# Start-up reordering: split load of the last recurrent weight block, first-step gate matmuls split into two signalled parts, and input products for the third step pair moved earlier

A Trainium2 kernel in raw Bass, reviewed for correctness before it was run.

## The reference

~~~python
import numpy as np
import jax
import jax.numpy as jnp
def _softmax(x, axis=-1):
    return jax.nn.softmax(x, axis=axis)
def _gelu(x):
    return jax.nn.gelu(x, approximate=True)
def _silu(x):
    return jax.nn.silu(x)
def _sigmoid(x):
    return jax.nn.sigmoid(x)
def _layernorm(x, axis=-1, eps=1e-05):
    m = jnp.mean(x, axis=axis, keepdims=True)
    v = jnp.var(x, axis=axis, keepdims=True)
    return (x - m) / jnp.sqrt(v + eps)
def _scatter_add(tgt, idx, src, axis=0):
    return tgt.at[idx].add(src)
def _segment_sum(src, seg, n):
    return jax.ops.segment_sum(src, seg, n)
kernel_name = 'mk_cond_resid_d2_seqx_r4_ea204d'
def setup_inputs(seed: int=0):
    np.random.seed(seed)
    _w = jnp.asarray
    def _rec_inputs():
        import jax
        import jax.numpy as jnp
        _rk = jax.random.key(seed)
        x = -0.000125 + 0.9999 * jax.random.normal(jax.random.fold_in(_rk, 1), (16, 256, 512), jnp.float32)
        _lenS = 256 - jax.random.randint(jax.random.fold_in(_rk, 7), (16,), 0, max(1, 256 // 4) + 1, jnp.int32)
        _lenS2 = 256 - jax.random.randint(jax.random.fold_in(_rk, 8), (16,), 0, max(1, 256 // 4) + 1, jnp.int32)
        cond_2048 = 0.000782532 + 0.100527 * jax.random.normal(jax.random.fold_in(_rk, 11), (16, 512), jnp.float32)
        return (x, cond_2048)
    x, cond_2048 = _rec_inputs()
    def _L0_cond_setup():
        import jax, jax.numpy as jnp
        import numpy as np
        key = jax.random.key(seed)
        k1, k2 = jax.random.split(key)
        B, T, C, K = (4, 1024, 512, 4)
        x = jax.random.normal(k1, (B, T, C), dtype=jnp.float32)
        w = jax.random.normal(k2, (K, 1, C), dtype=jnp.float32) * 0.1
        return {'x': x, 'w': w}
    _L0_cond_all = _L0_cond_setup()
    _L0_cond_in = {k: v for k, v in _L0_cond_all.items() if k in ()}
    del _L0_cond_all
    def _L1_cond_setup():
        import jax, jax.numpy as jnp
        import numpy as np
        B, T, D = (16, 128, 512)
        key = jax.random.key(seed)
        k0, k1, k2, k3 = jax.random.split(key, 4)
        scale = 1.0 / np.sqrt(D)
        return {'initial_state': jax.random.normal(k0, (B, D), jnp.float32), 'inputs': jax.random.normal(k1, (B, T, D), jnp.float32), 'W_ih': jax.random.normal(k2, (D, 3 * D), jnp.float32) * scale, 'W_hh': jax.random.normal(k3, (D, 3 * D), jnp.float32) * scale, 'b_ih': jnp.zeros((3 * D,), jnp.float32), 'b_hh': jnp.zeros((3 * D,), jnp.float32)}
    _L1_cond_all = _L1_cond_setup()
    _L1_cond_in = {k: v for k, v in _L1_cond_all.items() if k in ('W_ih', 'W_hh', 'b_ih', 'b_hh')}
    del _L1_cond_all
    return {'x': x, 'cond_2048': cond_2048, 'L1_cond_W_ih': _L1_cond_in['W_ih'], 'L1_cond_W_hh': _L1_cond_in['W_hh'], 'L1_cond_b_ih': _L1_cond_in['b_ih'], 'L1_cond_b_hh': _L1_cond_in['b_hh']}
def reference(x, cond_2048, L1_cond_W_ih, L1_cond_W_hh, L1_cond_b_ih, L1_cond_b_hh):
    import jax
    import jax.numpy as jnp
    def _L0_cond_ref(x, w):
        import jax, jax.numpy as jnp
        import numpy as np
        K = w.shape[0]
        C = x.shape[-1]
        y = jax.lax.conv_general_dilated(x, w, window_strides=(1,), padding=[(K - 1, 0)], dimension_numbers=('NHC', 'HIO', 'NHC'), feature_group_count=C)
        return y
    def _L1_cond_ref(initial_state, inputs, W_ih, W_hh, b_ih, b_hh):
        import jax, jax.numpy as jnp
        import numpy as np
        B, T, D = (16, 128, 512)
        def cell(h, x):
            gi = x @ W_ih + b_ih
            gh = h @ W_hh + b_hh
            i_r, i_z, i_n = jnp.split(gi, 3, axis=-1)
            h_r, h_z, h_n = jnp.split(gh, 3, axis=-1)
            r = jax.nn.sigmoid(i_r + h_r)
            z = jax.nn.sigmoid(i_z + h_z)
            n = jnp.tanh(i_n + r * h_n)
            h_new = (1.0 - z) * n + z * h
            return (h_new, h_new)
        xs = jnp.swapaxes(inputs, 0, 1)
        _, hs = jax.lax.scan(cell, initial_state, xs)
        return jnp.swapaxes(hs, 0, 1)
    x = x + _L0_cond_ref(x, cond_2048[:, None, :])
    x = x + _L1_cond_ref(cond_2048, x, L1_cond_W_ih, L1_cond_W_hh, L1_cond_b_ih, L1_cond_b_hh)
    return x
_drawn_inputs = setup_inputs
def setup_inputs(seed=0):
    import zlib
    import numpy as np
    out = dict(_drawn_inputs(seed))
    spreads = {'L1_cond_b_ih': (0.0, 0.1), 'L1_cond_b_hh': (0.0, 0.1)}
    factors = {}
    for name, (base, spread) in spreads.items():
        noise = np.random.default_rng([zlib.crc32(name.encode()), seed]).standard_normal(out[name].shape)
        drawn = base * np.exp(spread * noise) if base else spread * noise
        out[name] = jnp.asarray(drawn.astype(out[name].dtype))
    for name, factor in factors.items():
        out[name] = (out[name] * factor).astype(out[name].dtype)
    return out
~~~

## The kernel before

This version passed the check below.

~~~python
import concourse.bass as bass
from concourse import mybir
from contextlib import ExitStack
F32 = mybir.dt.float32
BF16 = mybir.dt.bfloat16
ALU = mybir.AluOpType
ACT = mybir.ActivationFunctionType
P = 128
J, C, D = 4, 4, 32
B, T, F = 16, 256, 512
K = 16
CB = C * B
H = 2
CH = C // H
HB = CH * B
G = 2 * CH
TB = 16
NB = T // TB
BANDED = range(1, C)
NQ = P // G
W2 = 2 * TB
LONG = [(a, min(a + W2, T)) for a in range(W2 + TB, T, W2)]
KEEP = 144
LAP = K - 1 + W2
QT = 4
NT = TB // QT
TAPS = 3 * K
FEW = 4
WARM = 6
LATE = 18
IDLE = {1: 4, 2: 2}
M2 = T // 2
RZ, IN, END = CH * D, 3 * CH * D, 4 * CH * D
Q = 3
STORES = [(n * TB, (n + 1) * TB) for n in range(NB - 1)] + [(T - 16, T - 8), (T - 8, T - 2), (T - 2, T)]
def build(nc, x, cond, w_ih, w_hh, b_ih, b_hh, out):
    assert J * D == P
    ctx = ExitStack()
    with ctx:
        def sb(name, shape, dt=F32):
            return ctx.enter_context(nc.sbuf_tensor(name, shape, dt))
        def pb(name, n=512):
            return ctx.enter_context(nc.psum_tensor(name, [P, n], F32))
        def sem(name):
            return ctx.enter_context(nc.semaphore(name))
        def halves(name):
            return [sem(f"{name}{f}") for f in range(H)]
        x1 = sb("x1", [P, C, KEEP * B])
        xs = sb("xs", [P, C, TB * B])
        xw = {c: sb(f"xw{c}", [P, NQ, 2, B]) for c in BANDED}
        tz = {c: sb(f"tz{c}", [P, NQ, G * K]) for c in BANDED}
        xb = [sb(f"xb{k}", [P, C, LAP * B]) for k in range(2)]
        cpad = sb("cpad", [P, C, TAPS])
        eye = sb("eye", [P, P])
        wih = sb("wih", [P, C, 3 * C, P])
        whh = sb("whh", [P, C, 4 * F])
        cnd = sb("cnd", [P, C, B])
        bih = sb("bih", [P, 3 * C])
        bhh = sb("bhh", [P, 3 * C])
        bcol = sb("bcol", [P, H, 4, CH])
        bc = sb("bc", [P, H, END])
        pre = sb("pre", [P, B])
        zeros = sb("zeros", [P, 512], BF16)
        gt = sb("gt", [P, H, G, D])
        gn = sb("gn", [P, 2, 2, H, CH, B, 2])
        rz = sb("rz", [P, H, 2, HB, 2])
        an = sb("an", [P, H, HB, 2])
        zcp = sb("zcp", [P, H, 2 * CH, B, 2])
        nzh = sb("nzh", [P, H, 2 * CH, B, 2])
        hp = sb("hp", [P, 2, 2 * C + 1, B, 2])
        pg = [[pb(f"pg{q}{f}") for f in range(H)] for q in range(Q)]
        pcv = [pb(f"pcv{q}") for q in range(2)]
        scratch = nc.dram_tensor("taps", (P, C, TAPS), F32)
        s_cnd = sem("s_cnd")
        s_small = sem("s_small")
        s_xs = sem("s_xs")
        s_wih = [sem(f"s_wih{c}") for c in range(C)]
        s_whh = [sem(f"s_whh{c}") for c in range(C)]
        s_whn = sem("s_whn")
        s_xw = {c: sem(f"s_xw{c}") for c in BANDED}
        s_xe = sem("s_xe")
        s_early = sem("s_early")
        s_xb = [[sem(f"s_xb{k}{c}") for c in range(C)] for k in range(len(LONG))]
        s_scr = sem("s_scr")
        s_tz = {c: sem(f"s_tz{c}") for c in BANDED}
        s_out = [sem(f"s_out{k}") for k in range(len(STORES))]
        s_zero = sem("s_zero")
        s_clear = sem("s_clear")
        s_cp = sem("s_cp")
        s_band = sem("s_band")
        s_bits = sem("s_bits")
        s_bcol = sem("s_bcol")
        s_bc = sem("s_bc")
        s_first = sem("s_first")
        s_eye = sem("s_eye")
        s_dg = sem("s_dg")
        s_c3 = sem("s_c3")
        s_ev = sem("s_ev")
        s_long = sem("s_long")
        s_cv = sem("s_cv")
        s_x1 = sem("s_x1")
        s_seed = halves("s_seed")
        s_gi = halves("s_gi")
        s_tin = halves("s_tin")
        s_gh = halves("s_gh")
        s_trz = halves("s_trz")
        s_tn = halves("s_tn")
        s_rz = halves("s_rz")
        s_zc = halves("s_zc")
        s_zh = halves("s_zh")
        s_an = halves("s_an")
        s_n = halves("s_n")
        s_h = halves("s_h")
        s_o = sem("s_o")
        block = ctx.enter_context(nc.Block())
        def h_of(t, c):
            return hp[:, (t + 1) % 2, 1:, :, 1].rearrange("p (c u) b -> p u c b", u=2)[:, 0, c]
        def diagonal(lag):
            return xb[0][:, :, :].rearrange("p c n -> p (c n)")[:, lag * P:(lag + 1) * P]
        def chunks(a):
            return a.rearrange("p (c b) -> p c b", b=B)
        def x1_of(c, a, b):
            return x1[:, c, a % KEEP * B:(a % KEEP + b - a) * B]
        def window(k):
            return xb[k % 2]
        def share(total, steps, t):
            a, b = steps
            return range(total * min(max(t - a, 0), b - a) // (b - a), total * min(max(t + 1 - a, 0), b - a) // (b - a))
        ROUNDS = {1: 4, 2: 6, 3: 8}
        TURNED = {1: (5, 7), 2: (7, 9), 3: (9, 12)}
        EARLY = (1, 12)
        SPANS = [(a - W2 - 4, a - 4) for a, _ in LONG]
        BAND = {1: 0, 2: 2, 3: 4}
        WINDOWS = {1: (1, 3), 2: (3, 5), 3: (5, 7)}
        PIECES = 4
        FIRST = [(lag, c) for lag in range(FEW) for c in range(C - 1)]
        REST = [(lag, c) for lag in range(K) for c in range(C - 1)]
        EVERY = [(lag, c) for c in range(C) for lag in range(K)]
        def arriving(k, c):
            at = SPANS[k][0] + W2 // C * c
            return (at - 3, at - 1) if k == c == 0 else (at - 6, at - 2)
        @block.sync
        def _(sp):
            def band(c, g):
                if c == BANDED[0] and g == 0:
                    sp.wait_ge(s_scr, 16)
                    sp.wait_ge(s_band, len(BANDED))
                sp.dma_start(tz[c][W2 * g:W2 * (g + 1), :, g * K:(g + 1) * K],
                             bass.AP(scratch, (g * C + c) * TAPS, [[1, W2], [G * C * TAPS, NQ], [1, K]])
                             ).then_inc(s_tz[c], 16)
            def load(c, q):
                i, g = divmod(q, G)
                sp.dma_start(xw[c][W2 * g:W2 * (g + 1), :, i, :],
                             x[:, c, TB * i * B:(TB * i + W2) * B].rearrange("(p e) (w b) -> e w p b", e=G, b=B)[g]
                             ).then_inc(s_xw[c], 16)
            def load_long(k, c, i):
                a, b = LONG[k]
                if i == c == k == 0:
                    sp.wait_ge(s_c3, 1)
                if i == c == 0 and k == 1:
                    sp.wait_ge(s_early, K)
                if i == 0 and k >= 2:
                    sp.wait_ge(s_long, len(EVERY) * (k - 2) + K * (c + 1))
                n = (K - 1 + b - a) * B
                at, to = n * i // PIECES, n * (i + 1) // PIECES
                first = (a - K + 1) * B
                sp.dma_start(window(k)[:, c, at:to], x[:, c, first + at:first + to]).then_inc(s_xb[k][c], 16)
            def store(k, c):
                a, b = STORES[k]
                sp.wait_ge(s_o, b)
                sp.dma_start(out[:, c, a * B:b * B], x1_of(c, a, b)).then_inc(s_out[k], 16)
            sp.dma_start(cnd[:, :, :], cond).then_inc(s_cnd, 16)
            sp.dma_start(xs[:, :, :], x[:, :, 0:TB * B]).then_inc(s_xs, 16)
            for c in range(C):
                sp.dma_start(wih[:, c, :, :], w_ih[:, c, :, :]).then_inc(s_wih[c], 16)
            for c in range(C):
                sp.dma_start(whh[:, c, F:], w_hh[:, c, :]).then_inc(s_whh[c], 16)
            for c in range(C):
                sp.wait_ge(s_whh[c], 16)
            sp.dma_start(xb[1][:, 0, :], x[:, 0, B:(W2 + TB) * B]).then_inc(s_xe, 16)
            for t in range(T):
                sp.wait_ge(s_h[0], t + 1)
                for c in BANDED:
                    if t == BAND[c]:
                        for g in range(G):
                            band(c, g)
                    for q in share(2 * G, WINDOWS[c], t):
                        load(c, q)
                for k in range(len(LONG)):
                    for c in range(C):
                        for i in share(PIECES, arriving(k, c), t):
                            load_long(k, c, i)
                for k, (a, b) in enumerate(STORES[:NB - 1]):
                    for c in share(C, (b, b + C), t):
                        store(k, c)
                for k, (a, b) in enumerate(STORES[NB - 1:-1], NB - 1):
                    if b == t:
                        sp.wait_ge(s_o, b)
                        sp.dma_start(out[:, :, a * B:b * B], x1_of(slice(None), a, b)).then_inc(s_out[k], 16)
            a, b = STORES[-1]
            sp.wait_ge(s_o, b)
            sp.dma_start(out[:, :, a * B:b * B], x1_of(slice(None), a, b)).then_inc(s_out[len(STORES) - 1], 16)
            for k in range(len(STORES)):
                sp.wait_ge(s_out[k], 16 * (C if k < NB - 1 else 1))
        @block.gpsimd
        def _(pool):
            pool.memset(cpad[:, :, :], 0.0).then_inc(s_cp, 1)
            pool.memset(eye[:, :], 1.0).then_inc(s_eye, 1)
            pool.wait_ge(s_eye, 1)
            pool.affine_select(eye[:, :], eye[:, :], [[-1, P]], ALU.is_equal, 0.0, base=0,
                               channel_multiplier=1).then_inc(s_eye, 1)
            pool.wait_ge(s_cnd, 16)
            pool.wait_ge(s_cp, 1)
            pool.tensor_copy(cpad[:, :, K:2 * K], cnd[:, :, :]).then_inc(s_cp, 1)
            pool.wait_ge(s_cp, 2)
            pool.tensor_scalar(cpad[:, :, 2 * K - 1:2 * K], cpad[:, :, 2 * K - 1:2 * K], 1.0, None,
                               ALU.add).then_inc(s_cp, 1)
            pool.memset(an[:, :, :, :], 0.0).then_inc(s_zero, 1)
            pool.memset(rz[:, :, :, :, :], 0.0).then_inc(s_zero, 1)
            pool.memset(zcp[:, :, :, :, :], 0.0).then_inc(s_zero, 1)
            pool.memset(nzh[:, :, :, :, :], 0.0).then_inc(s_zero, 1)
            pool.wait_ge(s_bc, H)
            for c in BANDED:
                pool.memset(tz[c][:, :, :], 0.0).then_inc(s_band, 1)
            def add_out(t):
                for f in range(H):
                    pool.wait_ge(s_h[f], t + 2)
                o = x1_of(slice(None), t, t + 1)
                pool.tensor_tensor(o, o, h_of(t, slice(None)), ALU.add).then_inc(s_o, 1)
            for t in range(T):
                for f in range(H):
                    pool.wait_ge(s_rz[f], t + 1)
                    pool.wait_ge(s_h[f], t + 1)
                    pool.tensor_tensor(nzh[:, f, ::2, :, 1], chunks(rz[:, f, 1, :, 1]),
                                       h_of(t - 1, slice(f * CH, (f + 1) * CH)),
                                       ALU.mult).then_inc(s_zh[f], 1)
                    if f == 0 and t:
                        add_out(t - 1)
            add_out(T - 1)
        @block.tensor
        def _(pe):
            def product(m, f, c):
                if m < 2 and f == 0:
                    pe.wait_ge(s_wih[c], 16)
                if m < 2 and c < C - 1:
                    pe.wait_ge(s_first, len(FIRST))
                if c == 0:
                    pe.wait_ge(s_seed[f], m + 1)
                    if FEW <= 2 * m < TB:
                        pe.wait_ge(s_first, len(FIRST) + len(REST))
                    elif TB <= 2 * m < LONG[0][0]:
                        pe.wait_ge(s_x1, NT * len(BANDED))
                        pe.wait_ge(s_early, K)
                    elif 2 * m >= LONG[0][0]:
                        pe.wait_ge(s_long, len(EVERY) * sum(a <= 2 * m for a, _ in LONG))
                for j in range(J):
                    i = pe.matmul(pg[m % Q][f][D * j:D * (j + 1), RZ:END], x1_of(c, 2 * m, 2 * m + 2),
                                  wih[:, c, :, :].rearrange("p (g k) (j d) -> p j g k d", g=3, j=J)
                                  [:, j, :, f * CH:(f + 1) * CH],
                                  start=False, stop=True, skip_group_check=True)
                if c == C - 1:
                    i.then_inc(s_gi[f], 1)
            def recur(t, f, c):
                for j in range(J):
                    i = pe.matmul(pg[t // 2 % Q][f][D * j:D * (j + 1), 0:IN],
                                  hp[:, t % 2, 2 * c + 1 - t % 2:2 * c + 3 - t % 2, :, 1].rearrange("p u b -> p (u b)"),
                                  whh[:, c, 0:3 * F].rearrange("p (g j f n) -> p j f g n", g=3, j=J, f=H)[:, j, f],
                                  start=False, stop=True, skip_group_check=True)
                return i
            def recur_first(f, c):
                hh = hp[:, 0, 2 * c + 1:2 * c + 3, :, 1].rearrange("p u b -> p (u b)")
                for j in range(J):
                    o = pg[0][f][D * j:D * (j + 1), :]
                    pe.matmul(o[:, RZ:IN], hh,
                              whh[:, c, F:3 * F].rearrange("p (g j f n) -> p j f g n", g=2, j=J, f=H)[:, j, f],
                              start=False, stop=True, skip_group_check=True)
                    i = pe.matmul(o[:, 0:RZ], hh,
                                  whh[:, c, 3 * F:].rearrange("p (j f n) -> p j f n", j=J, f=H)[:, j, f],
                                  start=False, stop=True, skip_group_check=True)
                return i
            def turn(c, r):
                k = c - BANDED[0]
                if r == 0:
                    pe.wait_ge(s_xw[c], 128)
                    pe.wait_ge(s_tz[c], 64)
                    if k >= 2:
                        pe.wait_ge(s_x1, NT * (k - 1))
                for j in range(J):
                    i = pe.matmul(pcv[k % 2][D * j:D * (j + 1), r * G * K:(r + 1) * G * K],
                                  xw[c][:, j * NQ // J + r, :, :].rearrange("p i b -> p (i b)"),
                                  tz[c][:, j * NQ // J + r, :], start=True, stop=True)
                if r == NQ // J - 1:
                    i.then_inc(s_cv, 1)
            def tap(lag, w, begin=False):
                return pe.matmul(pcv[0][:, lag * B:TB * B], w, xs[:, C - 1, 0:(TB - lag) * B],
                                 start=begin, stop=lag == K - 1, skip_group_check=True)
            pe.wait_ge(s_clear, 1)
            for q in range(Q):
                for f in range(H):
                    pe.matmul(pg[q][f][:, :], zeros[:, 0:P], zeros[:, :], start=True, stop=True).then_inc(s_bits, 1)
            for _ in range(WARM):
                pe.matmul(pcv[0][:, :], zeros[:, 0:P], zeros[:, :], start=True, stop=True)
            pe.wait_ge(s_xs, 16)
            pe.wait_ge(s_eye, 2)
            tap(0, eye[:, :], True)
            for lag in range(K):
                pe.wait_ge(s_dg, lag + 1)
                i = tap(lag, diagonal(lag))
            i.then_inc(s_c3, 1)
            for c in range(C):
                if c == C - 1:
                    pe.wait_ge(s_ev, 1)
                for m in range(2):
                    for f in range(H):
                        product(m, f, c)
            pe.wait_ge(s_tin[0], 1)
            pe.wait_ge(s_tin[1], 1)
            for f in range(H):
                pe.wait_ge(s_h[f], 1)
            for c in range(C):
                pe.wait_ge(s_whh[c], 16)
                if c < C - 1:
                    pe.wait_ge(s_whn, c + 1)
                for f in range(H):
                    if c < C - 1:
                        recur(0, f, c)
                    else:
                        recur_first(f, c).then_inc(s_gh[f], 1)
                for _ in range(IDLE.get(c, 0)):
                    pe.matmul(pcv[0][:, :], zeros[:, 0:P], zeros[:, :], start=True, stop=True)
            for c in range(C):
                product(2, 0, c)
            pe.wait_ge(s_whn, C)
            for t in range(1, T):
                m = t // 2
                if t % 2 == 0:
                    pe.wait_ge(s_tin[0], m + 1)
                    pe.wait_ge(s_tin[1], m + 1)
                pe.wait_ge(s_h[0], t + 1)
                recur(t, 0, 0)
                recur(t, 0, 1)
                recur(t, 1, 0)
                pe.wait_ge(s_h[1], t + 1)
                recur(t, 0, 2)
                recur(t, 0, 3).then_inc(s_gh[0], 1)
                recur(t, 1, 1)
                recur(t, 1, 2)
                recur(t, 1, 3).then_inc(s_gh[1], 1)
                for c in range(C):
                    if m + 2 < M2:
                        product(m + 2, t % 2, c)
                    for e, at in ROUNDS.items():
                        for r in range(2 * c, 2 * c + 2):
                            if t == at:
                                turn(e, r)
        @block.scalar
        def _(act):
            def seed(m, f):
                if m < Q:
                    act.wait_ge(s_bits, 2 * Q)
                    act.wait_ge(s_bc, H)
                else:
                    act.wait_ge(s_tn[f], 2 * (m - Q) + 2)
                act.activation(pg[m % Q][f][:, 0:END], bc[:, f, :], ACT.Copy).then_inc(s_seed[f], 1)
            act.dma_start(bih[:, :], b_ih).then_inc(s_small, 16)
            act.dma_start(bhh[:, :], b_hh).then_inc(s_small, 16)
            act.wait_ge(s_cp, 3)
            act.dma_start(scratch[:, :, :], cpad[:, :, :]).then_inc(s_scr, 16)
            act.wait_ge(s_eye, 2)
            act.wait_ge(s_cnd, 16)
            for lag in range(K):
                act.activation(diagonal(lag), eye[:, :], ACT.Copy, scale=cnd[:, C - 1, K - 1 - lag:K - lag]).then_inc(s_dg, 1)
            for m in range(Q):
                for f in range(H):
                    seed(m, f)
            act.wait_ge(s_c3, 1)
            act.activation(x1[:, C - 1, 0:TB * B], pcv[0][:, 0:TB * B], ACT.Copy).then_inc(s_ev, 1)
            act.activation(pre[:, :], cnd[:, 0, :], ACT.Sigmoid)
            for c in range(C):
                act.wait_ge(s_whh[c], 16)
                act.activation(whh[:, c, 0:F], whh[:, c, 3 * F:], ACT.Copy).then_inc(s_whn, 1)
            act.wait_ge(s_zero, 4)
            for t in range(T):
                u = slice(t % 2 * B, (t % 2 + 1) * B)
                for f in range(H):
                    act.wait_ge(s_trz[f], t + 1)
                    act.activation(rz[:, f, :, :, 1].rearrange("p g (c b) -> p (g c) b", b=B), gt[:, f, :, u],
                                   ACT.Sigmoid).then_inc(s_rz[f], 1)
                    act.activation(zcp[:, f, ::2, :, 1], gt[:, f, CH:, u],
                                   ACT.Sigmoid, scale=-1.0).then_inc(s_zc[f], 1)
                    act.wait_ge(s_an[f], t + 1)
                    act.activation(nzh[:, f, ::2, :, 0], chunks(an[:, f, :, 1]), ACT.Tanh).then_inc(s_n[f], 1)
                if t % 2 and t // 2 + Q < M2:
                    for f in range(H):
                        seed(t // 2 + Q, f)
        @block.vector
        def _(dve):
            def first(q):
                lag, c = FIRST[q]
                if lag:
                    dve.wait_ge(s_first, q - (C - 1) + 1)
                a, b = lag, FEW
                o = x1[:, c, a * B:b * B]
                dve.scalar_tensor_tensor(o, xs[:, c, (a - lag) * B:(b - lag) * B], cnd[:, c, K - 1 - lag:K - lag],
                                         o if lag else xs[:, c, a * B:b * B], ALU.mult, ALU.add).then_inc(s_first, 1)
            def rest(q):
                lag, c = REST[q]
                if lag:
                    dve.wait_ge(s_first, len(FIRST) + q - (C - 1) + 1)
                a, b = max(FEW, lag), TB
                o = x1[:, c, a * B:b * B]
                dve.scalar_tensor_tensor(o, xs[:, c, (a - lag) * B:(b - lag) * B], cnd[:, c, K - 1 - lag:K - lag],
                                         o if lag else xs[:, c, a * B:b * B], ALU.mult, ALU.add).then_inc(s_first, 1)
            def long(k, q):
                lag, c = EVERY[q]
                a, b = LONG[k]
                if lag == 0:
                    dve.wait_ge(s_xb[k][c], 16 * PIECES)
                if q == 0 and b > KEEP:
                    for n in range(max(a - KEEP, 0) // TB, (b - 1 - KEEP) // TB + 1):
                        dve.wait_ge(s_out[n], 16 * C)
                if lag:
                    dve.wait_ge(s_long, len(EVERY) * k + q)
                o, xx, n = x1_of(c, a, b), window(k), b - a
                now = xx[:, c, (K - 1) * B:(K - 1 + n) * B]
                dve.scalar_tensor_tensor(o, xx[:, c, (K - 1 - lag) * B:(K - 1 - lag + n) * B],
                                         cnd[:, c, K - 1 - lag:K - lag],
                                         o if lag else now, ALU.mult, ALU.add).then_inc(s_long, 1)
            def early(lag):
                if lag:
                    dve.wait_ge(s_early, lag)
                else:
                    dve.wait_ge(s_xe, 16)
                o, xx, n = x1_of(0, TB, TB + W2), xb[1], W2 * B
                dve.scalar_tensor_tensor(o, xx[:, 0, (K - 1 - lag) * B:(K - 1 - lag) * B + n],
                                         cnd[:, 0, K - 1 - lag:K - lag],
                                         o if lag else xx[:, 0, (K - 1) * B:(K - 1) * B + n],
                                         ALU.mult, ALU.add).then_inc(s_early, 1)
            def spread(c, q):
                k = c - BANDED[0]
                if q == 0:
                    dve.wait_ge(s_cv, k + 1)
                lo, hi = K - 1 - q * QT, K - 1 - q * QT - QT
                cols = pcv[k % 2][:, :].rearrange("p (d s) -> p s d", s=K)[:, lo:(hi if hi >= 0 else None):-1, :]
                o = x1[:, c, TB * B:(TB + W2) * B].rearrange("p (i t b) -> p t i b", i=2, b=B)[:, q * QT:(q + 1) * QT]
                dve.transpose(o, cols).then_inc(s_x1, 1)
            def transpose_in(m, f):
                dve.wait_ge(s_gi[f], m + 1)
                dve.transpose(gn[:, m % 2, :, f, :, :, 1].rearrange("p u c b -> p c u b"),
                              pg[m % Q][f][:, IN:END]).then_inc(s_tin[f], 1)
            def transpose_rz(t, f):
                dve.wait_ge(s_gh[f], t + 1)
                dve.transpose(gt[:, f, :, :].rearrange("p c r -> p (c r)"),
                              pg[t // 2 % Q][f][:, RZ:IN]).then_inc(s_trz[f], 1)
            def transpose_n(t, f):
                dve.transpose(gn[:, t // 2 % 2, :, f, :, :, 0].rearrange("p u c b -> p c u b"),
                              pg[t // 2 % Q][f][:, 0:RZ]).then_inc(s_tn[f], 1)
            def scan_n(t, f):
                dve.wait_ge(s_rz[f], t + 1)
                dve.wait_ge(s_tn[f], t + 1)
                dve.wait_ge(s_tin[f], t // 2 + 1)
                dve.tensor_tensor_scan(an[:, f].rearrange("p n s -> p (n s)"),
                                       rz[:, f, 0].rearrange("p n s -> p (n s)"),
                                       gn[:, t // 2 % 2, t % 2, f].rearrange("p c b s -> p (c b s)"),
                                       0.0, ALU.mult, ALU.add).then_inc(s_an[f], 1)
            def scan_h(t, f):
                dve.wait_ge(s_n[f], t + 1)
                dve.wait_ge(s_zh[f], t + 1)
                dve.wait_ge(s_zc[f], t + 1)
                if t > 1:
                    dve.wait_ge(s_o, t - 1)
                a, n = 2 * f * CH + 1, 2 * CH - 1
                dve.tensor_tensor_scan(hp[:, (t + 1) % 2, a:a + n].rearrange("p c b s -> p (c b s)"),
                                       zcp[:, f, 0:n].rearrange("p c b s -> p (c b s)"),
                                       nzh[:, f, 0:n].rearrange("p c b s -> p (c b s)"),
                                       0.0, ALU.mult, ALU.add).then_inc(s_h[f], 1)
            dve.memset(zeros[:, :], 0.0).then_inc(s_clear, 1)
            dve.memset(hp[:, :, :, :, :], 0.0).then_inc(s_clear, 1)
            dve.wait_ge(s_cnd, 16)
            dve.wait_ge(s_clear, 2)
            for f in range(H):
                dve.tensor_copy(h_of(-1, slice(f * CH, (f + 1) * CH)),
                                cnd[:, f * CH:(f + 1) * CH, :]).then_inc(s_h[f], 1)
            dve.wait_ge(s_small, 32)
            dve.tensor_copy(bcol[:, :, 3, :], bih[:, 2 * C:].rearrange("p (f k) -> p f k", f=H)).then_inc(s_bcol, 1)
            dve.tensor_copy(bcol[:, :, 0, :], bhh[:, 2 * C:].rearrange("p (f k) -> p f k", f=H)).then_inc(s_bcol, 1)
            for g in range(2):
                dve.tensor_tensor(bcol[:, :, 1 + g, :], bih[:, g * C:(g + 1) * C].rearrange("p (f k) -> p f k", f=H),
                                  bhh[:, g * C:(g + 1) * C].rearrange("p (f k) -> p f k", f=H),
                                  ALU.add).then_inc(s_bcol, 1)
            dve.wait_ge(s_bcol, 4)
            for f in range(H):
                dve.transpose(bc[:, f, :].rearrange("p (k d) -> p k d", d=D),
                              bcol[:, f].rearrange("p s k -> p (s k)").unsqueeze(2).to_broadcast([P, 4 * CH, D])
                              ).then_inc(s_bc, 1)
            dve.wait_ge(s_xs, 16)
            for q in range(len(FIRST)):
                first(q)
            for q in range(len(REST) - LATE):
                rest(q)
            dve.wait_ge(s_zero, 4)
            transpose_in(0, 0)
            transpose_in(0, 1)
            for q in range(len(REST) - LATE, len(REST)):
                rest(q)
            for t in range(T):
                transpose_rz(t, 0)
                transpose_n(t, 0)
                scan_n(t, 0)
                transpose_rz(t, 1)
                transpose_n(t, 1)
                scan_h(t, 0)
                scan_n(t, 1)
                if t == 0:
                    transpose_in(1, 0)
                m = (t + 1) // 2 + 1
                if m < M2:
                    transpose_in(m, 1 - t % 2)
                scan_h(t, 1)
                for c, steps in TURNED.items():
                    for q in share(NT, steps, t):
                        spread(c, q)
                for lag in share(K, EARLY, t):
                    early(lag)
                for k, steps in enumerate(SPANS):
                    for q in share(len(EVERY), steps, t):
                        long(k, q)
    return nc
def kernel(x, cond_2048, L1_cond_W_ih, L1_cond_W_hh, L1_cond_b_ih, L1_cond_b_hh):
    import numpy as np
    import concourse.bacc as bacc
    from concourse.bass_utils import run_bass_kernel_spmd
    def rows(a):
        return np.ascontiguousarray(np.asarray(a).reshape(J, C, D, -1).transpose(0, 2, 1, 3).reshape(P, C, -1))
    def bias(b):
        return np.ascontiguousarray(np.asarray(b).reshape(3, J, C, D).transpose(1, 3, 0, 2).reshape(P, 3 * C))
    w_ih = rows(L1_cond_W_ih).reshape(P, C, 3, J, C, D).transpose(0, 1, 2, 4, 3, 5).reshape(P, C, 3 * C, P)
    arrays = {
        "x": rows(np.asarray(x).transpose(2, 1, 0).reshape(F, T * B)),
        "cond": rows(np.asarray(cond_2048).T),
        "w_ih": np.ascontiguousarray(w_ih),
        "w_hh": rows(L1_cond_W_hh),
        "b_ih": bias(L1_cond_b_ih),
        "b_hh": bias(L1_cond_b_hh),
    }
    nc = bacc.Bacc("TRN2", target_bir_lowering=False, num_devices=1)
    args = [nc.dram_tensor(n, a.shape, F32, kind="ExternalInput").ap() for n, a in arrays.items()]
    out = nc.dram_tensor("out", (P, C, T * B), F32, kind="ExternalOutput").ap()
    build(nc, *args, out)
    r = run_bass_kernel_spmd(nc, [arrays], core_ids=[0])
    got = r.results[0]["out"].reshape(J, D, C, T, B).transpose(4, 3, 0, 2, 1)
    return np.ascontiguousarray(got.reshape(B, T, F))
~~~

## The change

The change shortens the time before the first recurrent step. The initial x window now loads from the scalar queue, and the last quarter of `w_hh` arrives as two DMAs, so the reset/update gates of step 0 can run and be transposed before the candidate columns land. `recur_first` becomes `recur_rz` and `recur_n`, with a new semaphore pair `s_gf` announcing the gate part. Parts of the `m == 2` input products fill the tensor engine's waiting time, and `product` takes a `last` argument so that `s_gi` is still raised after the final contribution.

~~~diff
--- before.py
+++ after.py
@@ -27,9 +27,9 @@
 TAPS = 3 * K
 FEW = 4
 WARM = 6
 LATE = 18
-IDLE = {1: 4, 2: 2}
+IDLE = {0: 3, 1: 4}
 M2 = T // 2
 RZ, IN, END = CH * D, 3 * CH * D, 4 * CH * D
 Q = 3
 STORES = [(n * TB, (n + 1) * TB) for n in range(NB - 1)] + [(T - 16, T - 8), (T - 8, T - 2), (T - 2, T)]
@@ -75,8 +75,9 @@
         s_small = sem("s_small")
         s_xs = sem("s_xs")
         s_wih = [sem(f"s_wih{c}") for c in range(C)]
         s_whh = [sem(f"s_whh{c}") for c in range(C)]
+        s_whl = sem("s_whl")
         s_whn = sem("s_whn")
         s_xw = {c: sem(f"s_xw{c}") for c in BANDED}
         s_xe = sem("s_xe")
         s_early = sem("s_early")
@@ -101,8 +102,9 @@
         s_x1 = sem("s_x1")
         s_seed = halves("s_seed")
         s_gi = halves("s_gi")
         s_tin = halves("s_tin")
+        s_gf = halves("s_gf")
         s_gh = halves("s_gh")
         s_trz = halves("s_trz")
         s_tn = halves("s_tn")
         s_rz = halves("s_rz")
@@ -169,15 +171,15 @@
                 a, b = STORES[k]
                 sp.wait_ge(s_o, b)
                 sp.dma_start(out[:, c, a * B:b * B], x1_of(c, a, b)).then_inc(s_out[k], 16)
             sp.dma_start(cnd[:, :, :], cond).then_inc(s_cnd, 16)
-            sp.dma_start(xs[:, :, :], x[:, :, 0:TB * B]).then_inc(s_xs, 16)
             for c in range(C):
                 sp.dma_start(wih[:, c, :, :], w_ih[:, c, :, :]).then_inc(s_wih[c], 16)
-            for c in range(C):
+            for c in range(C - 1):
                 sp.dma_start(whh[:, c, F:], w_hh[:, c, :]).then_inc(s_whh[c], 16)
-            for c in range(C):
-                sp.wait_ge(s_whh[c], 16)
+            sp.dma_start(whh[:, C - 1, F:3 * F], w_hh[:, C - 1, 0:2 * F]).then_inc(s_whh[C - 1], 16)
+            sp.dma_start(whh[:, C - 1, 3 * F:], w_hh[:, C - 1, 2 * F:]).then_inc(s_whl, 16)
+            sp.wait_ge(s_whh[C - 1], 16)
             sp.dma_start(xb[1][:, 0, :], x[:, 0, B:(W2 + TB) * B]).then_inc(s_xe, 16)
             for t in range(T):
                 sp.wait_ge(s_h[0], t + 1)
                 for c in BANDED:
@@ -238,13 +240,15 @@
                         add_out(t - 1)
             add_out(T - 1)
         @block.tensor
         def _(pe):
-            def product(m, f, c):
+            def product(m, f, c, last=C - 1):
                 if m < 2 and f == 0:
                     pe.wait_ge(s_wih[c], 16)
                 if m < 2 and c < C - 1:
                     pe.wait_ge(s_first, len(FIRST))
+                if m == 2 and c == C - 1:
+                    pe.wait_ge(s_seed[f], m + 1)
                 if c == 0:
                     pe.wait_ge(s_seed[f], m + 1)
                     if FEW <= 2 * m < TB:
                         pe.wait_ge(s_first, len(FIRST) + len(REST))
@@ -257,25 +261,28 @@
                     i = pe.matmul(pg[m % Q][f][D * j:D * (j + 1), RZ:END], x1_of(c, 2 * m, 2 * m + 2),
                                   wih[:, c, :, :].rearrange("p (g k) (j d) -> p j g k d", g=3, j=J)
                                   [:, j, :, f * CH:(f + 1) * CH],
                                   start=False, stop=True, skip_group_check=True)
-                if c == C - 1:
+                if c == last:
                     i.then_inc(s_gi[f], 1)
             def recur(t, f, c):
                 for j in range(J):
                     i = pe.matmul(pg[t // 2 % Q][f][D * j:D * (j + 1), 0:IN],
                                   hp[:, t % 2, 2 * c + 1 - t % 2:2 * c + 3 - t % 2, :, 1].rearrange("p u b -> p (u b)"),
                                   whh[:, c, 0:3 * F].rearrange("p (g j f n) -> p j f g n", g=3, j=J, f=H)[:, j, f],
                                   start=False, stop=True, skip_group_check=True)
                 return i
-            def recur_first(f, c):
-                hh = hp[:, 0, 2 * c + 1:2 * c + 3, :, 1].rearrange("p u b -> p (u b)")
+            def recur_rz(f, c):
                 for j in range(J):
-                    o = pg[0][f][D * j:D * (j + 1), :]
-                    pe.matmul(o[:, RZ:IN], hh,
-                              whh[:, c, F:3 * F].rearrange("p (g j f n) -> p j f g n", g=2, j=J, f=H)[:, j, f],
-                              start=False, stop=True, skip_group_check=True)
-                    i = pe.matmul(o[:, 0:RZ], hh,
+                    i = pe.matmul(pg[0][f][D * j:D * (j + 1), RZ:IN],
+                                  hp[:, 0, 2 * c + 1:2 * c + 3, :, 1].rearrange("p u b -> p (u b)"),
+                                  whh[:, c, F:3 * F].rearrange("p (g j f n) -> p j f g n", g=2, j=J, f=H)[:, j, f],
+                                  start=False, stop=True, skip_group_check=True)
+                return i
+            def recur_n(f, c):
+                for j in range(J):
+                    i = pe.matmul(pg[0][f][D * j:D * (j + 1), 0:RZ],
+                                  hp[:, 0, 2 * c + 1:2 * c + 3, :, 1].rearrange("p u b -> p (u b)"),
                                   whh[:, c, 3 * F:].rearrange("p (j f n) -> p j f n", j=J, f=H)[:, j, f],
                                   start=False, stop=True, skip_group_check=True)
                 return i
             def turn(c, r):
@@ -316,21 +323,26 @@
             pe.wait_ge(s_tin[0], 1)
             pe.wait_ge(s_tin[1], 1)
             for f in range(H):
                 pe.wait_ge(s_h[f], 1)
-            for c in range(C):
+            for c in range(C - 1):
                 pe.wait_ge(s_whh[c], 16)
-                if c < C - 1:
-                    pe.wait_ge(s_whn, c + 1)
+                pe.wait_ge(s_whn, c + 1)
                 for f in range(H):
-                    if c < C - 1:
-                        recur(0, f, c)
-                    else:
-                        recur_first(f, c).then_inc(s_gh[f], 1)
+                    recur(0, f, c)
+                if c < H:
+                    product(2, c, C - 1, C - 2)
                 for _ in range(IDLE.get(c, 0)):
                     pe.matmul(pcv[0][:, :], zeros[:, 0:P], zeros[:, :], start=True, stop=True)
-            for c in range(C):
-                product(2, 0, c)
+            product(2, 0, 0, C - 2)
+            pe.wait_ge(s_whh[C - 1], 16)
+            for f in range(H):
+                recur_rz(f, C - 1).then_inc(s_gf[f], 1)
+            pe.wait_ge(s_whl, 16)
+            for f in range(H):
+                recur_n(f, C - 1).then_inc(s_gh[f], 1)
+            for c in range(1, C - 1):
+                product(2, 0, c, C - 2)
             pe.wait_ge(s_whn, C)
             for t in range(1, T):
                 m = t // 2
                 if t % 2 == 0:
@@ -346,10 +358,10 @@
                 recur(t, 1, 1)
                 recur(t, 1, 2)
                 recur(t, 1, 3).then_inc(s_gh[1], 1)
                 for c in range(C):
-                    if m + 2 < M2:
-                        product(m + 2, t % 2, c)
+                    if m + 2 < M2 and not (t == 1 and c == C - 1):
+                        product(m + 2, t % 2, c, C - 2 if t == 1 else C - 1)
                     for e, at in ROUNDS.items():
                         for r in range(2 * c, 2 * c + 2):
                             if t == at:
                                 turn(e, r)
@@ -361,8 +373,9 @@
                     act.wait_ge(s_bc, H)
                 else:
                     act.wait_ge(s_tn[f], 2 * (m - Q) + 2)
                 act.activation(pg[m % Q][f][:, 0:END], bc[:, f, :], ACT.Copy).then_inc(s_seed[f], 1)
+            act.dma_start(xs[:, :, :], x[:, :, 0:TB * B]).then_inc(s_xs, 16)
             act.dma_start(bih[:, :], b_ih).then_inc(s_small, 16)
             act.dma_start(bhh[:, :], b_hh).then_inc(s_small, 16)
             act.wait_ge(s_cp, 3)
             act.dma_start(scratch[:, :, :], cpad[:, :, :]).then_inc(s_scr, 16)
@@ -376,9 +389,9 @@
             act.wait_ge(s_c3, 1)
             act.activation(x1[:, C - 1, 0:TB * B], pcv[0][:, 0:TB * B], ACT.Copy).then_inc(s_ev, 1)
             act.activation(pre[:, :], cnd[:, 0, :], ACT.Sigmoid)
             for c in range(C):
-                act.wait_ge(s_whh[c], 16)
+                act.wait_ge(s_whh[c] if c < C - 1 else s_whl, 16)
                 act.activation(whh[:, c, 0:F], whh[:, c, 3 * F:], ACT.Copy).then_inc(s_whn, 1)
             act.wait_ge(s_zero, 4)
             for t in range(T):
                 u = slice(t % 2 * B, (t % 2 + 1) * B)
@@ -448,12 +461,17 @@
                 dve.wait_ge(s_gi[f], m + 1)
                 dve.transpose(gn[:, m % 2, :, f, :, :, 1].rearrange("p u c b -> p c u b"),
                               pg[m % Q][f][:, IN:END]).then_inc(s_tin[f], 1)
             def transpose_rz(t, f):
-                dve.wait_ge(s_gh[f], t + 1)
+                if t == 0:
+                    dve.wait_ge(s_gf[f], 1)
+                else:
+                    dve.wait_ge(s_gh[f], t + 1)
                 dve.transpose(gt[:, f, :, :].rearrange("p c r -> p (c r)"),
                               pg[t // 2 % Q][f][:, RZ:IN]).then_inc(s_trz[f], 1)
             def transpose_n(t, f):
+                if t == 0:
+                    dve.wait_ge(s_gh[f], 1)
                 dve.transpose(gn[:, t // 2 % 2, :, f, :, :, 0].rearrange("p u c b -> p c u b"),
                               pg[t // 2 % Q][f][:, 0:RZ]).then_inc(s_tn[f], 1)
             def scan_n(t, f):
                 dve.wait_ge(s_rz[f], t + 1)
~~~

## The check

The check is the build for the chip, then a run in the instruction-level simulator with its race detector on. The run must end, and the outputs must be finite and agree with the reference within bounds. The ways it can end:

A. it passes
B. a data race: two accesses to the same memory (SBUF, PSUM or DRAM) that nothing orders, a PSUM bank conflict among them
C. a semaphore race: a wait that different increments can meet, or an increment or clear that is not ordered with a wait and can change what the wait sees
D. deadlock or hang: instructions wait on each other for ever, whether the build finds the cycle, the simulator stops, or the run times out
E. NaN or inf turns up in an output or on the way
F. wrong values: finite, but they differ from the reference by more than the check allows
G. a read of memory that was never written or still holds another tile's data, or an access out of bounds
H. the build refuses the kernel: no space, an operand or instruction that the hardware rules do not allow, or a check of the builder such as low-precision accumulation
I. the chip stops the program with an error

## The review, before the run

**Step 0 in banks `pg[0][f]` (least trust).** Before, `recur_first` wrote columns 0:RZ and RZ:IN and raised `s_gh[f]` once, after both. The vector engine therefore read the bank only when the tensor engine had finished with it.

Now `recur_rz(f, C - 1).then_inc(s_gf[f], 1)` releases `transpose_rz(0, f)`, which reads `pg[0][f][:, RZ:IN]`, columns 64:192 over 128 partitions. The tensor engine goes on to `pe.wait_ge(s_whl, 16)` and `recur_n(f, C - 1)`, which writes columns 0:64 of the same `pg[0][f]` in all four 32-partition quadrants.

- Nothing makes `recur_n` wait for the transpose. `s_whl` comes from a DMA, and the tensor engine waits on no `s_trz`. Its next wait on vector progress past this point is `s_h[0] >= 2`.
- Nothing makes the transpose wait for `recur_n`. `s_gh[f]` is awaited only in `transpose_n`, after `transpose_rz` has been issued.

The bytes are disjoint, but each `pg` tensor is one 2 KiB bank (512 fp32). The Trainium skill's PSUM page says a tensor-engine write and a vector read in one bank and quadrant collide even at disjoint columns, and must be ordered by semaphore.

For f = 0, only `recur_rz(1, 3)` and the arrival of the 256 KiB candidate block separate the two accesses. That is timing, not order. For f = 1, `transpose_rz(0, 1)` follows `scan_n(0, 0)`, which puts it after `s_gh[0]`. `recur_n(1, 3)` comes after that signal, so this pair is unordered too.

The rest of the kernel respects the bank rule. `recur(0, ...)` writes 0:IN and `transpose_in(0, f)` reads IN:END, which are disjoint, yet the code waits for `s_tin[0]` and `s_tin[1]` first. Each half also has its own bank. Waiting for `s_trz[f] >= 1` before `recur_n(f, ...)` would restore the order.

**`m == 2` products.** `product(2, f, 3, 2)` runs for f = 0, 1 after its own wait `s_seed[f] >= 3`. `x1[:, 3]` was covered by `s_ev` and `wih[3]` by `s_wih[3]`. For f = 0, columns c = 0, 1, 2 follow before the loop. For f = 1 they run at t = 1, where c = 3 is skipped. Each half gets four contributions, and `s_gi[f]` reaches 3 at c = 2, which matches `transpose_in(2, f)`. Bank `pg[2][f]` has no reader before that. Safe.

**Deadlock.** `product(2, 0, 0, C - 2)` waits for `s_first >= 12 + 48 = 60` before the first gates. The vector engine finishes those 60 after `transpose_in(0, 0)` and `transpose_in(0, 1)`, which need `s_gi[f] >= 1`, raised earlier. The scalar engine issues seeds 0 to 2 before `s_c3`. No cycle.

**Weights.** `w_hh[:, 3, 0:2F]` goes to `whh[:, 3, F:3F]` and `w_hh[:, 3, 2F:]` to `3F:4F`, so shapes agree. `recur_rz` reads only the first part after `s_whh[3]`. `recur_n` and the scalar copy read the second after `s_whl`. The copy's target 0:F is first read after `s_whn >= C`. Safe.

**Semaphores.** `s_gf[f]` gets one increment and one wait of 1. `s_gh[f]` still reaches t + 1 at step t. `s_xs` and `s_whl` have one DMA each. The three added semaphores fit. No ambiguous wait.

**Moved DMA and idle matmuls.** All readers of `xs` still wait for `s_xs`. Dropping the sync engine's waits on `s_whh[0..2]` removes no consumer's wait. The idle matmuls write `pcv[0]` after `s_ev`, so the scalar read of that bank is complete.

**Numerics and initialisation.** Only the order of accumulation changes. Written-bits are still set by the opening zero matmuls, and every accumulating matmul into `pg` uses `start=False` on a seeded bank.

The doubt left is whether the detector compares PSUM accesses by bank and by ordering, or only by bytes or actual overlap in time.

Chances: A 22%, B 70%, C 2%, D 2%, E 0.5%, F 1.5%, G 1%, H 0.5%, I 0.5%.

Forecast: B.

## The result

The version failed with a data race.

~~~text
PsumBankConflict: PSUM bank conflict (core 0): DVE READ(pg00) and the earlier PE WRITE(pg00) both use PSUM bank 0, partitions 0-31, and nothing orders them: the earlier instruction is PE instruction #145 and engine DVE is only synchronized with PE instructions through #140. Two engines may not access one 2048-byte PSUM bank within the same 32-partition quadrant at the same time, reads included and whether or not their bytes overlap (here partitions 0-31 on PE and 0-127 on DVE): the bank is one single-ported RAM per partition and the hardware does not arbitrate. On trn2 the NEFF runs to completion and NRT reports TRAINIUM_NC_ERROR_TYPE_PSUM_COLLISION (NRT_EXEC_COMPLETED_WITH_ERR, code 1004), a colliding read can return corrupted data and a colliding Activation or DVE write is mostly dropped; measured for every pairing of a PE write, an Activation read or write and a DVE read or write in one block, clean across quadrants and across banks. Order the two with a semaphore wait, or put them on different banks. (neuron-cc's scheduler fences such pairs, in a pass concourse does not run; Tile serializes the accesses to each PSUM bank.)
Prior Instruction I-3165 :  PE Matmult wait:S[s_whl]>=16 out=[dt.float32@pg00_set:[[512, 32], [1, 64]]] in=[dt.float32@whh_set+7680:[[8192, 128], [1, 64]], dt.float32@hp_set+225:[[576, 128], [2, 32]]] start_tensor_calc=False stop_tensor_calc=True tile_size=(128, 32) tile_position=(0, 0) 
Current Instruction I-20007 : DVE StreamTranspose wait:S[s_gf0]>=1 out=[dt.float32@gt_set:[[256, 128], [1, 128]]] in=[dt.float32@pg00_set+64:[[512, 128], [1, 128]]]  update:S[s_trz0]++1
~~~

## The repair

A later version passed the same check. Against the failing version:

~~~diff
--- before.py
+++ after.py
@@ -100,10 +100,11 @@
         s_long = sem("s_long")
         s_cv = sem("s_cv")
         s_x1 = sem("s_x1")
+        s_seed_n = sem("s_seed_n")
         s_seed = halves("s_seed")
         s_gi = halves("s_gi")
         s_tin = halves("s_tin")
-        s_gf = halves("s_gf")
+        s_gn = sem("s_gn")
         s_gh = halves("s_gh")
         s_trz = halves("s_trz")
         s_tn = halves("s_tn")
@@ -280,7 +281,7 @@
                 return i
             def recur_n(f, c):
                 for j in range(J):
-                    i = pe.matmul(pg[0][f][D * j:D * (j + 1), 0:RZ],
+                    i = pe.matmul(pcv[1][D * j:D * (j + 1), f * RZ:(f + 1) * RZ],
                                   hp[:, 0, 2 * c + 1:2 * c + 3, :, 1].rearrange("p u b -> p (u b)"),
                                   whh[:, c, 3 * F:].rearrange("p (j f n) -> p j f n", j=J, f=H)[:, j, f],
                                   start=False, stop=True, skip_group_check=True)
@@ -305,6 +306,7 @@
             for q in range(Q):
                 for f in range(H):
                     pe.matmul(pg[q][f][:, :], zeros[:, 0:P], zeros[:, :], start=True, stop=True).then_inc(s_bits, 1)
+            pe.matmul(pcv[1][:, :], zeros[:, 0:P], zeros[:, :], start=True, stop=True).then_inc(s_bits, 1)
             for _ in range(WARM):
                 pe.matmul(pcv[0][:, :], zeros[:, 0:P], zeros[:, :], start=True, stop=True)
             pe.wait_ge(s_xs, 16)
@@ -324,11 +326,12 @@
             pe.wait_ge(s_tin[1], 1)
             for f in range(H):
                 pe.wait_ge(s_h[f], 1)
+            pe.wait_ge(s_seed_n, H)
             for c in range(C - 1):
                 pe.wait_ge(s_whh[c], 16)
-                pe.wait_ge(s_whn, c + 1)
                 for f in range(H):
-                    recur(0, f, c)
+                    recur_rz(f, c)
+                    recur_n(f, c)
                 if c < H:
                     product(2, c, C - 1, C - 2)
                 for _ in range(IDLE.get(c, 0)):
@@ -336,10 +339,10 @@
             product(2, 0, 0, C - 2)
             pe.wait_ge(s_whh[C - 1], 16)
             for f in range(H):
-                recur_rz(f, C - 1).then_inc(s_gf[f], 1)
+                recur_rz(f, C - 1).then_inc(s_gh[f], 1)
             pe.wait_ge(s_whl, 16)
-            for f in range(H):
-                recur_n(f, C - 1).then_inc(s_gh[f], 1)
+            recur_n(0, C - 1)
+            recur_n(1, C - 1).then_inc(s_gn, 1)
             for c in range(1, C - 1):
                 product(2, 0, c, C - 2)
             pe.wait_ge(s_whn, C)
@@ -369,7 +372,7 @@
         def _(act):
             def seed(m, f):
                 if m < Q:
-                    act.wait_ge(s_bits, 2 * Q)
+                    act.wait_ge(s_bits, 2 * Q + 1)
                     act.wait_ge(s_bc, H)
                 else:
                     act.wait_ge(s_tn[f], 2 * (m - Q) + 2)
@@ -386,6 +389,8 @@
             for m in range(Q):
                 for f in range(H):
                     seed(m, f)
+            for f in range(H):
+                act.activation(pcv[1][:, f * RZ:(f + 1) * RZ], bc[:, f, 0:RZ], ACT.Copy).then_inc(s_seed_n, 1)
             act.wait_ge(s_c3, 1)
             act.activation(x1[:, C - 1, 0:TB * B], pcv[0][:, 0:TB * B], ACT.Copy).then_inc(s_ev, 1)
             act.activation(pre[:, :], cnd[:, 0, :], ACT.Sigmoid)
@@ -462,17 +467,15 @@
                 dve.transpose(gn[:, m % 2, :, f, :, :, 1].rearrange("p u c b -> p c u b"),
                               pg[m % Q][f][:, IN:END]).then_inc(s_tin[f], 1)
             def transpose_rz(t, f):
-                if t == 0:
-                    dve.wait_ge(s_gf[f], 1)
-                else:
-                    dve.wait_ge(s_gh[f], t + 1)
+                dve.wait_ge(s_gh[f], t + 1)
                 dve.transpose(gt[:, f, :, :].rearrange("p c r -> p (c r)"),
                               pg[t // 2 % Q][f][:, RZ:IN]).then_inc(s_trz[f], 1)
             def transpose_n(t, f):
                 if t == 0:
-                    dve.wait_ge(s_gh[f], 1)
+                    dve.wait_ge(s_gn, 1)
+                g = pg[t // 2 % Q][f][:, 0:RZ] if t else pcv[1][:, f * RZ:(f + 1) * RZ]
                 dve.transpose(gn[:, t // 2 % 2, :, f, :, :, 0].rearrange("p u c b -> p c u b"),
-                              pg[t // 2 % Q][f][:, 0:RZ]).then_inc(s_tn[f], 1)
+                              g).then_inc(s_tn[f], 1)
             def scan_n(t, f):
                 dve.wait_ge(s_rz[f], t + 1)
                 dve.wait_ge(s_tn[f], t + 1)
~~~

## Which parts matter

Each of these was run through the same check:

- only the part of the repair at lines 103 to 103 (from `s_seed = halves("s_seed")`) of the failing version: failed with a data race, as before
- the repair without its part at lines 308 to 331 (from `for _ in range(WARM):`) of the failing version: deadlocked ("DeadlockException: Deadlock detected! / simulate(): machine quiescent with 33 timeline(s) still parked — deadlock: /   core 0 I-16781: parked on SemWait { wait: SyncWait { sync_type: semaphore, id: 172, ant_name: Some("s_bits"), wait_mode: sem_ge_imm, wait_value: Some(7), wait_reg: None }, receive_overhead_ns: 4 }")
- the repair without its part at lines 372 to 389 (from `act.wait_ge(s_bits, 2 * Q)`) of the failing version: deadlocked ("DeadlockException: Deadlock detected! / simulate(): machine quiescent with 19 timeline(s) still parked — deadlock: /   core 0 I-16834: parked on SemWait { wait: SyncWait { sync_type: semaphore, id: 193, ant_name: Some("s_trz0"), wait_mode: sem_ge_imm, wait_value: Some(1), wait_reg: None }, receive_overhead_ns: 8 }")

## Why

**Cause.** The failing version cuts step 0's last recurrent block into two groups of matmuls and signals after the first:

- `recur_rz(f, C - 1).then_inc(s_gf[f], 1)` writes `pg[0][f][D * j:D * (j + 1), RZ:IN]`, columns 64 to 191.
- After `pe.wait_ge(s_whl, 16)`, `recur_n(f, C - 1)` writes columns 0 to 63 of the same `pg[0][f]`.

On the vector engine `transpose_rz(0, f)` now waits only for `s_gf[f]` and reads columns 64 to 191 on 128 partitions. The columns are disjoint, but a `pg` tensor is 512 fp32 wide, which is one 2 KiB bank.

**The numbers in the message.** Counting tensor-engine matmuls in code order:

- 6 zero matmuls, 6 warm-up and 17 taps make 29.
- 64 for `product` with m = 0 and 1 make 93.
- The loop over c = 0, 1, 2 adds 24 for `recur`, 8 for `product(2, c, C - 1, C - 2)` and 7 idle, making 132.
- `product(2, 0, 0, C - 2)` makes 136.

So `recur_rz(0, 3)` is #137 to #140, `recur_rz(1, 3)` is #141 to #144, and the j = 0 matmul of `recur_n(0, 3)` is #145. That agrees with the reported `wait:S[s_whl]>=16`, 32 partitions and 64 columns.

`s_gf0` rises on #140, so the transpose is "only synchronized with PE instructions through #140". In the reported order #145 had already written when the transpose read. Neither of these two instructions waited for the other.

By the code the same gap exists for f = 1. `transpose_rz(0, 1)` is ordered after `s_gh[0]`, which rises on #148, while `recur_n(1, 3)` is #149 to #152. The run stopped at the first conflict and does not report this one.

**What the repair does.** It moves the step 0 recurrent candidate sum to another bank: `recur_n` writes `pcv[1][D * j:D * (j + 1), f * RZ:(f + 1) * RZ]`. After the gate matmuls, nothing on the tensor engine writes `pg[0][f]` until step 1, behind `pe.wait_ge(s_h[0], t + 1)`. This is a cure by separate banks.

The other lines make that bank usable:

- Both halves share `pcv[1]`, so one signal follows both: `recur_n(1, C - 1).then_inc(s_gn, 1)`, awaited by `transpose_n` at t = 0.
- The extra zero matmul, the two scalar seeds and `pe.wait_ge(s_seed_n, H)` prepare the accumulation.
- `recur(0, f, c)` becomes `recur_rz` plus `recur_n` for c = 0 to 2, so the whole recurrent candidate sum lands in `pcv[1]`.

Dropping `s_gf` for `s_gh` does not remove the conflict. It still releases the gate transpose before `recur_n`, and is safe only because the bank changed. Dropping `pe.wait_ge(s_whn, c + 1)` is a consequence too: the first pass no longer reads the copied columns `whh[:, c, 0:F]`.

**What the runs of parts show.** The `s_seed_n` declaration alone leaves the race. The two removals deadlock on counts:

- Without lines 308 to 331, the tensor engine raises `s_bits` six times near its start. The scalar engine, at its first seed, waits for 7.
- Without lines 372 to 389, nobody raises `s_seed_n`. By the code, the tensor engine stops at `pe.wait_ge(s_seed_n, H)` before step 0, so `s_gh` and then `s_trz` never rise. The printed park on `s_trz0` fits that.

These show that the parts depend on one another, not that each is needed against the race. The `recur_n` destination was not tried by itself.

**A smaller repair, not run.** Put `pe.wait_ge(s_trz[f], 1)` directly before each `recur_n(f, C - 1)` inside its loop. Waiting for both halves before the loop would hang: `transpose_rz(0, 1)` follows `transpose_n(0, 0)`, which needs `s_gh[0]` from `recur_n(0, C - 1)`.

## On a chip

Yes, whenever the two accesses overlap in time. The Trainium skill's PSUM page reports that a tensor-engine write and a vector read in one bank and quadrant raise the collision error even at disjoint columns, the run ending with status 1004, and that a colliding read mostly returns wrong data. Whether this kernel's timing would make them overlap on a chip is shown by no run.

## The review in hindsight

The review was right, and named the pair the tool reported: `recur_n(0, C - 1)` writing and `transpose_rz(0, 0)` reading bank `pg[0][0]`.

The step that decided it was searching for an order in both directions. It found that "the tensor engine waits on no `s_trz`", and that at step 0 `s_gh[f]` is awaited only in `transpose_n`, after `transpose_rz` has been issued. It did not let disjoint columns close the suspicion, but measured the tensor against the bank size. It also noticed that the kernel already fences the like case with `s_tin` before `recur(0, ...)`.

Its remaining doubt, whether the detector goes by bank and ordering or by bytes, is answered by the message: "whether or not their bytes overlap". Its f = 1 pair also follows from the code, though the run did not reach it. Its suggested wait on `s_trz[f]` is not the repair that was made, and was not run. No real flaw shows.

## What to carry to other kernels

When one completion signal is split so that a consumer can start on part of a PSUM tensor, list every later write by the producer to that bank and find the wait that orders each against the early read. Disjoint columns do not help: a tensor-engine write and a vector read in one bank and 32-partition quadrant need a semaphore between them, or different banks. A DMA wait between the two groups of matmuls does not order them against the reader. When the late part moves to another bank, its written-bits, seed, wait counts and signal must move with it; leaving out one side of those counts deadlocked here.
